# First version of a raw-Bass DLRM top tower: embedding gather, per-sample pairwise interaction and three-layer MLP with hand-written semaphores

A Trainium2 kernel in raw Bass, reviewed for correctness before it was run.

## The reference

~~~python
import numpy as np
import jax
import jax.numpy as jnp
def _softmax(x, axis=-1):
    return jax.nn.softmax(x, axis=axis)
def _gelu(x):
    return jax.nn.gelu(x, approximate=True)
def _silu(x):
    return jax.nn.silu(x)
def _sigmoid(x):
    return jax.nn.sigmoid(x)
def _layernorm(x, axis=-1, eps=1e-05):
    m = jnp.mean(x, axis=axis, keepdims=True)
    v = jnp.var(x, axis=axis, keepdims=True)
    return (x - m) / jnp.sqrt(v + eps)
def _scatter_add(tgt, idx, src, axis=0):
    return tgt.at[idx].add(src)
def _segment_sum(src, seg, n):
    return jax.ops.segment_sum(src, seg, n)
kernel_name = 'mk_dlrm_tower_d1_rec_r8_315771'
def setup_inputs(seed: int=0):
    np.random.seed(seed)
    _w = jnp.asarray
    def _rec_inputs():
        import jax
        import jax.numpy as jnp
        _tk = jax.random.key(seed)
        ids = jnp.stack([jax.random.randint(jax.random.fold_in(_tk, 200 + f), (512,), 0, v, jnp.int32) for f, v in enumerate([12500, 1250, 125000, 12500, 12500, 1250, 1000, 1000, 12500, 1000, 12500, 1250, 12500, 1250, 1000, 12500, 1000, 1000, 1000, 1250, 1250, 12500, 1250, 1250, 1250, 1250])], axis=1)
        tbl_0 = 0.05 * jax.random.normal(jax.random.fold_in(_tk, 500 + 0), (12500, 128), jnp.float32)
        tbl_1 = 0.05 * jax.random.normal(jax.random.fold_in(_tk, 500 + 1), (1250, 128), jnp.float32)
        tbl_2 = 0.05 * jax.random.normal(jax.random.fold_in(_tk, 500 + 2), (125000, 128), jnp.float32)
        tbl_3 = 0.05 * jax.random.normal(jax.random.fold_in(_tk, 500 + 3), (12500, 128), jnp.float32)
        tbl_4 = 0.05 * jax.random.normal(jax.random.fold_in(_tk, 500 + 4), (12500, 128), jnp.float32)
        tbl_5 = 0.05 * jax.random.normal(jax.random.fold_in(_tk, 500 + 5), (1250, 128), jnp.float32)
        tbl_6 = 0.05 * jax.random.normal(jax.random.fold_in(_tk, 500 + 6), (1000, 128), jnp.float32)
        tbl_7 = 0.05 * jax.random.normal(jax.random.fold_in(_tk, 500 + 7), (1000, 128), jnp.float32)
        tbl_8 = 0.05 * jax.random.normal(jax.random.fold_in(_tk, 500 + 8), (12500, 128), jnp.float32)
        tbl_9 = 0.05 * jax.random.normal(jax.random.fold_in(_tk, 500 + 9), (1000, 128), jnp.float32)
        tbl_10 = 0.05 * jax.random.normal(jax.random.fold_in(_tk, 500 + 10), (12500, 128), jnp.float32)
        tbl_11 = 0.05 * jax.random.normal(jax.random.fold_in(_tk, 500 + 11), (1250, 128), jnp.float32)
        tbl_12 = 0.05 * jax.random.normal(jax.random.fold_in(_tk, 500 + 12), (12500, 128), jnp.float32)
        tbl_13 = 0.05 * jax.random.normal(jax.random.fold_in(_tk, 500 + 13), (1250, 128), jnp.float32)
        tbl_14 = 0.05 * jax.random.normal(jax.random.fold_in(_tk, 500 + 14), (1000, 128), jnp.float32)
        tbl_15 = 0.05 * jax.random.normal(jax.random.fold_in(_tk, 500 + 15), (12500, 128), jnp.float32)
        tbl_16 = 0.05 * jax.random.normal(jax.random.fold_in(_tk, 500 + 16), (1000, 128), jnp.float32)
        tbl_17 = 0.05 * jax.random.normal(jax.random.fold_in(_tk, 500 + 17), (1000, 128), jnp.float32)
        tbl_18 = 0.05 * jax.random.normal(jax.random.fold_in(_tk, 500 + 18), (1000, 128), jnp.float32)
        tbl_19 = 0.05 * jax.random.normal(jax.random.fold_in(_tk, 500 + 19), (1250, 128), jnp.float32)
        tbl_20 = 0.05 * jax.random.normal(jax.random.fold_in(_tk, 500 + 20), (1250, 128), jnp.float32)
        tbl_21 = 0.05 * jax.random.normal(jax.random.fold_in(_tk, 500 + 21), (12500, 128), jnp.float32)
        tbl_22 = 0.05 * jax.random.normal(jax.random.fold_in(_tk, 500 + 22), (1250, 128), jnp.float32)
        tbl_23 = 0.05 * jax.random.normal(jax.random.fold_in(_tk, 500 + 23), (1250, 128), jnp.float32)
        tbl_24 = 0.05 * jax.random.normal(jax.random.fold_in(_tk, 500 + 24), (1250, 128), jnp.float32)
        tbl_25 = 0.05 * jax.random.normal(jax.random.fold_in(_tk, 500 + 25), (1250, 128), jnp.float32)
        _rk = jax.random.fold_in(_tk, 7)
        r_dense_features = 7.22013e-05 + 1.00017 * jax.random.normal(jax.random.fold_in(_rk, 101), (512, 128), jnp.float32)
        W_top1 = 0.0456912 * jax.random.normal(jax.random.fold_in(_tk, 801), (479, 512), jnp.float32)
        W_top2 = 0.0441942 * jax.random.normal(jax.random.fold_in(_tk, 802), (512, 256), jnp.float32)
        W_top3 = 0.0625 * jax.random.normal(jax.random.fold_in(_tk, 803), (256, 1), jnp.float32)
        b_top1 = jnp.zeros((512,), jnp.float32)
        b_top2 = jnp.zeros((256,), jnp.float32)
        return (r_dense_features, ids, tbl_0, tbl_1, tbl_2, tbl_3, tbl_4, tbl_5, tbl_6, tbl_7, tbl_8, tbl_9, tbl_10, tbl_11, tbl_12, tbl_13, tbl_14, tbl_15, tbl_16, tbl_17, tbl_18, tbl_19, tbl_20, tbl_21, tbl_22, tbl_23, tbl_24, tbl_25, W_top1, b_top1, W_top2, b_top2, W_top3)
    r_dense_features, ids, tbl_0, tbl_1, tbl_2, tbl_3, tbl_4, tbl_5, tbl_6, tbl_7, tbl_8, tbl_9, tbl_10, tbl_11, tbl_12, tbl_13, tbl_14, tbl_15, tbl_16, tbl_17, tbl_18, tbl_19, tbl_20, tbl_21, tbl_22, tbl_23, tbl_24, tbl_25, W_top1, b_top1, W_top2, b_top2, W_top3 = _rec_inputs()
    def _L0_rec_setup():
        import jax, jax.numpy as jnp
        import numpy as np
        FEATURE_NUM = 27
        key = jax.random.key(seed)
        k1, k2 = jax.random.split(key)
        B, N, D = (8192, FEATURE_NUM - 1, 128)
        dense_features = jax.random.normal(k1, (B, D), dtype=jnp.float32)
        sparse_features = jax.random.normal(k2, (B, N, D), dtype=jnp.float32)
        return {'dense_features': dense_features, 'sparse_features': sparse_features}
    _L0_rec_all = _L0_rec_setup()
    _L0_rec_in = {k: v for k, v in _L0_rec_all.items() if k in ()}
    del _L0_rec_all
    return {'r_dense_features': r_dense_features, 'ids': ids, 'tbl_0': tbl_0, 'tbl_1': tbl_1, 'tbl_2': tbl_2, 'tbl_3': tbl_3, 'tbl_4': tbl_4, 'tbl_5': tbl_5, 'tbl_6': tbl_6, 'tbl_7': tbl_7, 'tbl_8': tbl_8, 'tbl_9': tbl_9, 'tbl_10': tbl_10, 'tbl_11': tbl_11, 'tbl_12': tbl_12, 'tbl_13': tbl_13, 'tbl_14': tbl_14, 'tbl_15': tbl_15, 'tbl_16': tbl_16, 'tbl_17': tbl_17, 'tbl_18': tbl_18, 'tbl_19': tbl_19, 'tbl_20': tbl_20, 'tbl_21': tbl_21, 'tbl_22': tbl_22, 'tbl_23': tbl_23, 'tbl_24': tbl_24, 'tbl_25': tbl_25, 'W_top1': W_top1, 'b_top1': b_top1, 'W_top2': W_top2, 'b_top2': b_top2, 'W_top3': W_top3}
def reference(r_dense_features, ids, tbl_0, tbl_1, tbl_2, tbl_3, tbl_4, tbl_5, tbl_6, tbl_7, tbl_8, tbl_9, tbl_10, tbl_11, tbl_12, tbl_13, tbl_14, tbl_15, tbl_16, tbl_17, tbl_18, tbl_19, tbl_20, tbl_21, tbl_22, tbl_23, tbl_24, tbl_25, W_top1, b_top1, W_top2, b_top2, W_top3):
    import jax
    import jax.numpy as jnp
    def _L0_rec_ref(dense_features, sparse_features):
        import jax, jax.numpy as jnp
        import numpy as np
        FEATURE_NUM = 27
        combined = jnp.concatenate([dense_features[:, None, :], sparse_features], axis=1)
        interactions = jnp.einsum('bfd,bgd->bfg', combined, combined)
        iu, ju = jnp.triu_indices(FEATURE_NUM, k=1)
        return interactions[:, iu, ju]
    e = jnp.stack([tbl_0[ids[:, 0]], tbl_1[ids[:, 1]], tbl_2[ids[:, 2]], tbl_3[ids[:, 3]], tbl_4[ids[:, 4]], tbl_5[ids[:, 5]], tbl_6[ids[:, 6]], tbl_7[ids[:, 7]], tbl_8[ids[:, 8]], tbl_9[ids[:, 9]], tbl_10[ids[:, 10]], tbl_11[ids[:, 11]], tbl_12[ids[:, 12]], tbl_13[ids[:, 13]], tbl_14[ids[:, 14]], tbl_15[ids[:, 15]], tbl_16[ids[:, 16]], tbl_17[ids[:, 17]], tbl_18[ids[:, 18]], tbl_19[ids[:, 19]], tbl_20[ids[:, 20]], tbl_21[ids[:, 21]], tbl_22[ids[:, 22]], tbl_23[ids[:, 23]], tbl_24[ids[:, 24]], tbl_25[ids[:, 25]]], axis=1)
    z = _L0_rec_ref(r_dense_features, e)
    z = z.reshape(z.shape[0], -1)
    h = jnp.concatenate([z, r_dense_features], axis=1)
    h = jnp.maximum(h @ W_top1 + b_top1, 0.0)
    h = jnp.maximum(h @ W_top2 + b_top2, 0.0)
    y = h @ W_top3
    return y
_drawn_inputs = setup_inputs
def setup_inputs(seed=0):
    import zlib
    import numpy as np
    out = dict(_drawn_inputs(seed))
    spreads = {'b_top1': (0.0, 0.1), 'b_top2': (0.0, 0.1)}
    factors = {}
    for name, (base, spread) in spreads.items():
        noise = np.random.default_rng([zlib.crc32(name.encode()), seed]).standard_normal(out[name].shape)
        drawn = base * np.exp(spread * noise) if base else spread * noise
        out[name] = jnp.asarray(drawn.astype(out[name].dtype))
    for name, factor in factors.items():
        out[name] = (out[name] * factor).astype(out[name].dtype)
    return out
~~~

## The kernel

A first version; none has passed the check yet.

The kernel gathers 26 embeddings per sample and transposes every feature to put the embedding dimension on partitions. It forms a 27x27 Gram matrix per sample with column-tiled 32-row matmuls. A VectorE 32x32 block transpose brings each sample's Gram matrix onto its own partition. The 351 distinct pairs are read as 27 cyclic runs of 13, so one strided copy packs them and W_top1's rows are permuted on the host to match. The MLP runs with units on partitions, its bias and ReLU steps split between VectorE and ScalarE, and all ordering is by explicit semaphores.

~~~python
import concourse.bass as bass
from concourse import mybir
from contextlib import ExitStack
def dlrm_tower(nc, ids, dense, tables, w1_pairs, w1_dense, b1, w2, b2, w3, out):
    fp32 = mybir.dt.float32
    ALU = mybir.AluOpType
    ACT = mybir.ActivationFunctionType
    P = 128
    BATCH = out.shape[1]
    TILES = BATCH // P
    D = dense.shape[1]
    NT = len(tables)
    NF = NT + 1
    QUAD = 4
    NQ = -(-NF // QUAD)
    SHIFTS = NF // 2
    PITCH = NF + SHIFTS
    KI = 9
    KP = NF // KI
    H1, H2 = w1_dense.shape[1], w2.shape[1]
    M1, M2 = H1 // P, H2 // P
    BLK = 32
    QUADRANTS = P // BLK
    def quad_features(q):
        return range(QUAD * q, min(QUAD * q + QUAD, NF))
    def quad_samples_sem(q):
        return 16 * sum(1 for f in quad_features(q) if f > 0)
    ctx = ExitStack()
    with ctx:
        def sb(name, shape, dt=fp32):
            return ctx.enter_context(nc.sbuf_tensor(name, shape, dt))
        def ps(name, shape):
            return ctx.enter_context(nc.psum_tensor(name, shape, fp32))
        def sem(name):
            return ctx.enter_context(nc.semaphore(name))
        ids_sb = sb("ids_sb", [P, TILES, NT], mybir.dt.int32)
        emb = sb("emb", [P, TILES, NF, D])
        identity = sb("identity", [P, P])
        feat_t = sb("feat_t", [P, TILES, P * NF + BLK - NF])
        feat_v = feat_t[:, :, 0:P * NF].rearrange("p t (b f) -> p t b f", f=NF)
        pairs = sb("pairs", [P, BLK * PITCH])
        packed = sb("packed", [P, 2, NF * SHIFTS])
        pairs_t = sb("pairs_t", [KI * SHIFTS, TILES, KP, P])
        h1_t = sb("h1_t", [P, TILES, M1, P])
        h2_t = sb("h2_t", [P, TILES, M2, P])
        y_row = sb("y_row", [1, BATCH])
        w1p_sb = sb("w1p_sb", [KI * SHIFTS, KP, H1])
        w1d_sb = sb("w1d_sb", [P, H1])
        w2_sb = sb("w2_sb", [P, M1, H2])
        w3_sb = sb("w3_sb", [P, M2])
        b1_sb = sb("b1_sb", [P, M1])
        b2_sb = sb("b2_sb", [P, M2])
        tr_ps = [ps(f"tr_ps{i}", [P, QUAD, P]) for i in range(2)]
        gram_ps = ps("gram_ps", [P, BLK, BLK])
        h1_ps = [ps(f"h1_ps{i}", [P, QUAD, P]) for i in range(2)]
        y_bank = ps("y_bank", [P, QUAD, P])
        pairs_t_ps = ps("pairs_t_ps", [P, QUAD, P])
        h2_ps = [y_bank[:, 0, :], pairs_t_ps[:, QUAD - 1, :]]
        y_ps = y_bank[0:1, 1, :]
        ids_in = sem("ids_in")
        dense_in = sem("dense_in")
        weights_in = sem("weights_in")
        identity_zero = sem("identity_zero")
        identity_ready = sem("identity_ready")
        tail_zero = sem("tail_zero")
        gathered = [[sem(f"gathered_{t}_{q}") for q in range(NQ)] for t in range(TILES)]
        quad_transposed = sem("quad_transposed")
        quad_copied = [sem("quad_copied_dve"), sem("quad_copied_act")]
        gram_ready = sem("gram_ready")
        pairs_ready = sem("pairs_ready")
        packed_ready = sem("packed_ready")
        pairs_transposed = sem("pairs_transposed")
        pairs_t_ready = sem("pairs_t_ready")
        h1_summed = sem("h1_summed")
        h1_ready = [sem("h1_ready_dve"), sem("h1_ready_act")]
        h2_summed = sem("h2_summed")
        h2_ready = [sem("h2_ready_dve"), sem("h2_ready_act")]
        y_summed = sem("y_summed")
        y_ready = sem("y_ready")
        y_out = sem("y_out")
        block = ctx.enter_context(nc.Block())
        @block.sync
        def _(sp):
            sp.dma_start(ids_sb[:], ids).then_inc(ids_in, 16)
            sp.dma_start(emb[:, :, 0, :], dense.rearrange("(t p) d -> p t d", p=P)).then_inc(dense_in, 16)
            for dst, src in ((w1p_sb[:], w1_pairs), (w1d_sb[:], w1_dense),
                             (w2_sb[:], w2.rearrange("(k p) n -> p k n", p=P)),
                             (b1_sb[:], b1), (b2_sb[:], b2), (w3_sb[:], w3)):
                sp.dma_start(dst, src).then_inc(weights_in, 16)
            sp.wait_ge(y_ready, TILES)
            sp.dma_start(out, y_row[:]).then_inc(y_out, 16)
            sp.wait_ge(y_out, 16)
        @block.gpsimd
        def _(pool):
            nc.gpsimd.memset(feat_t[:, :, P * NF:], 0.0).then_inc(tail_zero, 1)
            nc.gpsimd.memset(identity[:], 0.0).then_inc(identity_zero, 1)
            pool.wait_ge(identity_zero, 1)
            nc.gpsimd.affine_select(out=identity[:], in_=identity[:], compare_op=ALU.not_equal, fill=1.0,
                                    base=0, pattern=[[-1, P]], channel_multiplier=1).then_inc(identity_ready, 1)
            pool.wait_ge(ids_in, 16)
            for t in range(TILES):
                for q in range(NQ):
                    for f in quad_features(q):
                        if f > 0:
                            pool.indirect_dma_start(
                                emb[:, t, f, :], None, tables[f - 1],
                                bass.IndirectOffsetOnAxis(ap=ids_sb[:, t, f - 1:f], axis=0),
                            ).then_inc(gathered[t][q], 16)
        def copy_quad(eng, copy, n):
            t, q = divmod(n, NQ)
            fs = quad_features(q)
            eng.wait_ge(quad_transposed, n + 1)
            copy(feat_v[:, t, :, fs[0]:fs[-1] + 1].rearrange("p b f -> p f b"),
                 tr_ps[n % 2][:, 0:len(fs), :]).then_inc(quad_copied[n % 2], 1)
        @block.vector
        def _(dve):
            def mlp_steps(t):
                dve.wait_ge(pairs_transposed, t + 1)
                nc.vector.tensor_copy(pairs_t[:, t, :, :], pairs_t_ps[0:KI * SHIFTS, 0:KP, :]).then_inc(
                    pairs_t_ready, 1)
                for m in range(0, M1, 2):
                    if t == 0 and m == 0:
                        dve.wait_ge(weights_in, 96)
                    dve.wait_ge(h1_summed, M1 * t + m + 1)
                    nc.vector.tensor_scalar(h1_t[:, t, m, :], h1_ps[m % 2][:, m // 2, :], b1_sb[:, m:m + 1], 0.0,
                                            ALU.add, ALU.max).then_inc(h1_ready[0], 1)
                dve.wait_ge(h2_summed, M2 * t + 1)
                nc.vector.tensor_scalar(h2_t[:, t, 0, :], h2_ps[0], b2_sb[:, 0:1], 0.0,
                                        ALU.add, ALU.max).then_inc(h2_ready[0], 1)
                dve.wait_ge(y_summed, t + 1)
                nc.vector.tensor_copy(y_row[:, t * P:(t + 1) * P], y_ps).then_inc(y_ready, 1)
            for t in range(TILES):
                for n in range(t * NQ, (t + 1) * NQ):
                    if n % 2 == 0:
                        copy_quad(dve, nc.vector.tensor_copy, n)
                dve.wait_ge(gram_ready, t + 1)
                if t >= 1:
                    dve.wait_ge(packed_ready, t)
                by_j = gram_ps[:].rearrange("p g j -> p j g")
                to_j = pairs[:].rearrange("p (i j) -> p j i", j=PITCH)
                nc.vector.transpose(to_j[:, 1:NF, :], by_j[:, 1:NF, :])
                nc.vector.transpose(to_j[:, NF:PITCH, :], by_j[:, 0:SHIFTS, :]).then_inc(pairs_ready, 1)
                dve.wait_ge(pairs_ready, t + 1)
                if t >= 2:
                    dve.wait_ge(pairs_transposed, t - 1)
                rows = pairs[:, 1:1 + NF * (PITCH + 1)].rearrange("p (i s) -> p i s", i=NF)
                nc.vector.tensor_copy(packed[:, t % 2, :].rearrange("p (i s) -> p i s", i=NF),
                                      rows[:, :, 0:SHIFTS]).then_inc(packed_ready, 1)
                mlp_steps(t)
        @block.scalar
        def _(act):
            act.wait_ge(weights_in, 96)
            for t in range(TILES):
                for n in range(t * NQ, (t + 1) * NQ):
                    if n % 2 == 1:
                        copy_quad(act, nc.scalar.copy, n)
                for m in range(1, M1, 2):
                    act.wait_ge(h1_summed, M1 * t + m + 1)
                    nc.scalar.activation(h1_t[:, t, m, :], h1_ps[m % 2][:, m // 2, :], ACT.Relu,
                                         bias=b1_sb[:, m:m + 1]).then_inc(h1_ready[1], 1)
                act.wait_ge(h2_summed, M2 * t + 2)
                nc.scalar.activation(h2_t[:, t, 1, :], h2_ps[1], ACT.Relu,
                                     bias=b2_sb[:, 1:2]).then_inc(h2_ready[1], 1)
        @block.tensor
        def _(pe):
            pe.wait_ge(identity_ready, 1)
            pe.wait_ge(dense_in, 16)
            pe.wait_ge(tail_zero, 1)
            for t in range(TILES):
                for n in range(t * NQ, (t + 1) * NQ):
                    q = n - t * NQ
                    pe.wait_ge(gathered[t][q], quad_samples_sem(q))
                    if n >= 2:
                        pe.wait_ge(quad_copied[n % 2], n // 2)
                    for k, f in enumerate(quad_features(q)):
                        last = nc.tensor.transpose(tr_ps[n % 2][:, k, :], emb[:, t, f, :], identity[:])
                    last.then_inc(quad_transposed, 1)
                n = (t + 1) * NQ
                pe.wait_ge(quad_copied[0], (n + 1) // 2)
                pe.wait_ge(quad_copied[1], n // 2)
                if t >= 1:
                    pe.wait_ge(pairs_ready, t)
                for g in range(BLK):
                    for c in range(QUADRANTS):
                        at = (BLK * c + g) * NF
                        last = nc.tensor.matmul(gram_ps[BLK * c:BLK * (c + 1), g, 0:NF],
                                                feat_t[:, t, at:at + BLK], feat_t[:, t, at:at + NF],
                                                start=True, stop=True)
                last.then_inc(gram_ready, 1)
                pe.wait_ge(packed_ready, t + 1)
                if t >= 1:
                    pe.wait_ge(h2_ready[1], t)
                for k in range(KP):
                    last = nc.tensor.transpose(pairs_t_ps[0:KI * SHIFTS, k, :],
                                               packed[:, t % 2, KI * SHIFTS * k:KI * SHIFTS * (k + 1)],
                                               identity[:])
                last.then_inc(pairs_transposed, 1)
                if t == 0:
                    pe.wait_ge(weights_in, 96)
                pe.wait_ge(pairs_t_ready, t + 1)
                for m in range(M1):
                    if t >= 1 or m >= 2:
                        pe.wait_ge(h1_ready[m % 2], (M1 // 2) * t + m // 2)
                    units = slice(m * P, (m + 1) * P)
                    nc.tensor.matmul(h1_ps[m % 2][:, m // 2, :], w1d_sb[:, units], feat_v[:, t, :, 0],
                                     start=True, stop=False)
                    for k in range(KP):
                        last = nc.tensor.matmul(h1_ps[m % 2][:, m // 2, :], w1p_sb[:, k, units], pairs_t[:, t, k, :],
                                                start=False, stop=(k == KP - 1))
                    last.then_inc(h1_summed, 1)
                for m in range(M2):
                    if t >= 1 and m == 0:
                        pe.wait_ge(y_ready, t)
                    for k in range(M1):
                        if m == 0:
                            pe.wait_ge(h1_ready[k % 2], (M1 // 2) * t + k // 2 + 1)
                        last = nc.tensor.matmul(h2_ps[m], w2_sb[:, k, m * P:(m + 1) * P], h1_t[:, t, k, :],
                                                start=(k == 0), stop=(k == M1 - 1))
                    last.then_inc(h2_summed, 1)
                for k in range(M2):
                    pe.wait_ge(h2_ready[k], t + 1)
                    last = nc.tensor.matmul(y_ps, w3_sb[:, k:k + 1], h2_t[:, t, k, :],
                                            start=(k == 0), stop=(k == M2 - 1))
                last.then_inc(y_summed, 1)
_TABLES = 26
_FEATURES = _TABLES + 1
def _pair_rows():
    import numpy as _np
    row = {}
    for a in range(_FEATURES):
        for b in range(a + 1, _FEATURES):
            row[a, b] = len(row)
    rows = [row[min(i, (i + s) % _FEATURES), max(i, (i + s) % _FEATURES)]
            for i in range(_FEATURES) for s in range(1, _FEATURES // 2 + 1)]
    return _np.array(rows)
def kernel(**inputs):
    import numpy as _np
    import concourse.bacc as _bacc
    from concourse import mybir as _mybir
    from concourse.bass_utils import run_bass_kernel_spmd as _run
    ids = _np.asarray(inputs["ids"])
    w1 = _np.asarray(inputs["W_top1"])
    batch = ids.shape[0]
    rows = _pair_rows()
    laid_out = {
        "ids": ids.reshape(batch // 128, 128, _TABLES).transpose(1, 0, 2),
        "dense": _np.asarray(inputs["r_dense_features"]),
        "w1_pairs": w1[rows].reshape(3, len(rows) // 3, -1).transpose(1, 0, 2),
        "w1_dense": w1[len(rows):],
        "b1": _np.asarray(inputs["b_top1"]).reshape(-1, 128).T,
        "w2": _np.asarray(inputs["W_top2"]),
        "b2": _np.asarray(inputs["b_top2"]).reshape(-1, 128).T,
        "w3": _np.asarray(inputs["W_top3"]).reshape(-1, 128).T,
    }
    for f in range(_TABLES):
        laid_out[f"tbl_{f}"] = _np.asarray(inputs[f"tbl_{f}"])
    nc = _bacc.Bacc("TRN2", target_bir_lowering=False, num_devices=1)
    arrays, aps = {}, {}
    for name, a in laid_out.items():
        a = _np.ascontiguousarray(a)
        arrays[f"in_{name}_dram"] = a
        aps[name] = nc.dram_tensor(f"in_{name}_dram", a.shape, _mybir.dt.from_np(a.dtype),
                                   kind="ExternalInput").ap()
    out = nc.dram_tensor("out_dram", (1, batch), _mybir.dt.float32, kind="ExternalOutput").ap()
    dlrm_tower(nc, aps["ids"], aps["dense"], [aps[f"tbl_{f}"] for f in range(_TABLES)],
               aps["w1_pairs"], aps["w1_dense"], aps["b1"], aps["w2"], aps["b2"], aps["w3"], out)
    r = _run(nc, [arrays], core_ids=[0])
    return r.results[0]["out_dram"].reshape(batch, 1)
~~~

## The check

The check is the build for the chip, then a run in the instruction-level simulator with its race detector on. The run must end, and the outputs must be finite and agree with the reference within bounds. The ways it can end:

A. it passes
B. a data race: two accesses to the same memory (SBUF, PSUM or DRAM) that nothing orders, a PSUM bank conflict among them
C. a semaphore race: a wait that different increments can meet, or an increment or clear that is not ordered with a wait and can change what the wait sees
D. deadlock or hang: instructions wait on each other for ever, whether the build finds the cycle, the simulator stops, or the run times out
E. NaN or inf turns up in an output or on the way
F. wrong values: finite, but they differ from the reference by more than the check allows
G. a read of memory that was never written or still holds another tile's data, or an access out of bounds
H. the build refuses the kernel: no space, an operand or instruction that the hardware rules do not allow, or a check of the builder such as low-precision accumulation
I. the chip stops the program with an error

## The review, before the run

**Sizes.** TILES=4, NF=27, NQ=7, SHIFTS=13, PITCH=40, KI=9, KP=3, M1=4, M2=2. PSUM holds two `tr_ps` (2 banks), `gram_ps` at 4 KiB (2), two `h1_ps` (2), `y_bank` and `pairs_t_ps`. That is exactly 8 banks, each tensor a whole number of banks. SBUF comes to about 150 KiB per partition, which fits. There are about 50 semaphores.

**Interaction layout.** `at:at + BLK` for sample 127 ends at 3429+32 = 3461, the exact row length. The last 5 columns are zeroed by Pool, and PE waits on `tail_zero`. For other samples, rows 27..31 hold products with the next sample, which are finite and unused.

The block transpose puts G[i, x mod 27] at `pairs[b, 40*i + x]` for x = 1..39. The view starting at column 1 with row length 41 reads x = i+1..i+13, at most 39. Column x = 0 is never written and never read. With 27 odd, shifts 1..13 cover each unordered pair once, and `_pair_rows` uses the same order. `reshape(3, 117, -1)` matches the three 117-column chunks of `packed`. `w1[351:]` is the dense part, as in the reference.

**Transpose banks.** PE writes `tr_ps[n % 2]` after `quad_copied[n % 2] >= n // 2`, which counts every earlier quad in that bank. VectorE takes even n and ScalarE odd n, so each semaphore has one incrementing engine. Before the Gram step the waits are (n+1)//2 and n//2: 4/3, 7/7, 11/10, 14/14 over the four tiles, all correct. The two engines write interleaved but disjoint columns of `feat_t`.

**Gather.** Each `gathered[t][q]` is awaited only at its full total, 48 for q = 0 and 6 and 64 otherwise. `weights_in` is awaited at 96, which is six DMAs. No partial count on a shared DMA semaphore is used.

**Gram, pairs, packed.** PE rewrites `gram_ps` after `pairs_ready >= t`. VectorE waits on its own `pairs_ready` before reading `pairs`, and on `packed_ready >= t` before overwriting it. `packed[t % 2]` is reused after `pairs_transposed >= t - 1`, which is tile t-2.

**MLP banks.**
- `h1_ps[m % 2]` holds m and m+2. PE waits `h1_ready[m % 2] >= 2*t + m // 2`, so no write enters a bank still being read. The earlier group in that bank is complete before the next `start=True` clears its written-bits.
- `h2_ps[0]` and `y_ps` share `y_bank`. The y matmul waits `h2_ready[0]`, and the next h2 waits `y_ready >= t`.
- `h2_ps[1]` sits in the `pairs_t_ps` bank. PE has passed `pairs_t_ready >= t + 1` before writing it, and waits `h2_ready[1] >= t` before the next pair transposes.

**Hang.** Within a tile the chain is linear: quads, Gram, pairs, packed, pair transpose, h1, h2, y. VectorE's m = 0 is released before PE needs it for m = 2, and ScalarE's m = 1 before m = 3. `y_ready` reaches 4 for the final store. No cycle found.

**Uninitialised reads.** Gram columns 27..31 are never read. All 128 partitions of the read columns are written, because M = 32 in each quadrant. `pairs_t` and `w1p_sb` are used on 117 partitions only.

**Numerics.** Everything is fp32. Biases are per-partition scalars on the unit axis, and ReLU is add-then-max on VectorE or `Relu` with bias on ScalarE.

**Least trust.** Two builder questions remain. The Gram matmul writes at start partitions 0/32/64/96 without naming a tile position. The Trainium skill's page "TensorE: Matmul & The Clock Gate" lists 96 as a legal column tile set by the output's start partition, so this should be accepted. `nc.vector.transpose` gets 3-D strided fp32 patterns, one side in PSUM across two banks. The innermost run is 32, so the blocks line up with j if free dimensions are flattened. A race detector that used bounding ranges would also object to the interleaved `feat_t` writes, but an exact one would not.

Chances: A 0.68, B 0.08, C 0.03, D 0.02, E 0.01, F 0.05, G 0.02, H 0.10, I 0.01.

Forecast: A

## The result

The version passed the check.

## Why

The run shows only that the build, the race detector and the value comparison were all satisfied. The reasons below come from the code; none was tested by leaving a part out.

**Gram rows through the block transpose.** Each Gram matmul uses `feat_t[:, t, at:at + BLK]` as its stationary operand: 32 columns, although a sample has 27 features. That writes all 32 partitions of the quadrant, so `nc.vector.transpose` never meets an unwritten row. Rows 27 to 31 hold finite products with the next sample's features. For sample 127 they hold products with the zeroed tail, which PE awaits by `pe.wait_ge(tail_zero, 1)`. A 27-column stationary operand would have left five partitions per quadrant unwritten, and the transpose would have read them (not run).

**The cyclic view.** After the transposes, `pairs` holds G[i, x mod 27] at 40*i + x for x from 1 to 39. The view `pairs[:, 1:1 + NF * (PITCH + 1)]` has rows of 41, so entry s of row i lies at 40*i + (i + 1 + s). The largest x is 26 + 13 = 39, the last column written. Rows of 40 would have read shifts that disagree with `_pair_rows`: wrong values, and no race (not run).

**One increment for several instructions.** Only the second transpose carries `.then_inc(pairs_ready, 1)`, and each PE group increments on `last`. This covers the earlier instructions because VectorE's queue is a strict FIFO and PE completes its matmuls in program order. VectorE still waits on its own `pairs_ready` before the packed copy, which a same-engine read after a write needs.

**Transpose banks.** `pe.wait_ge(quad_copied[n % 2], n // 2)` asks for every earlier copy of the same parity. Before the Gram step the counts are `(n + 1) // 2` and `n // 2`. With seven quads per tile, a tile begins on an even n or an odd n in turn, so a fixed four and three per tile would miscount: after two tiles the true totals are 7 and 7, where a fixed split gives 8 and 6. Waiting for 8 on the first semaphore at that point would hang, because PE has not yet issued a fifteenth quad (not run).

**Shared banks in the MLP.**
- `h1_ps[0]` is read by VectorE and `h1_ps[1]` by ScalarE. The wait for `(M1 // 2) * t + m // 2` keeps PE out of a bank until its last read is done.
- `h2_ps[0]` shares `y_bank` with `y_ps`. The y matmul waits `h2_ready[0]`, and the next tile's h2 waits `y_ready`.
- `h2_ps[1]` is the fourth slot of the `pairs_t_ps` bank. PE has passed `pairs_t_ready >= t + 1` before writing it, and `pe.wait_ge(h2_ready[1], t)` stands before the next pair transposes. That last wait is redundant here: the previous tile's y matmul already waited `h2_ready[1]` for the same count, and the odd quad copies of the new tile, which PE awaits before the Gram step, follow that read in ScalarE's queue. The bytes are disjoint, so an unordered write there would conflict in the bank only (not run).
- In every bank one accumulation group ends before the next `start=True`.

**DMA counts.** Each `gathered[t][q]` is awaited at its full total, 48 or 64, and `weights_in` at all 96. No partial total is taken as proof that one particular transfer landed.

**Not settled.** The wait on `pairs_transposed` before reusing `packed` looks redundant, because `mlp_steps` of the previous tile has already waited for a higher count. The margin by which the values agreed is not shown. Acceptance of the interleaved `feat_t` writes fits exact tracking of accesses, but the pass alone does not show how the detector tracks them.

## On a chip

By the skill page "Debugging Trainium Hangs", too many descriptors for the Pool queue's SBUF carveout can hang a chip. The code issues 104 indirect gathers (4 tiles of 26 tables) with no wait between them, and nothing shown says whether that many fit. Speed and fp32 matmul accuracy on a chip are likewise not shown.

## The review in hindsight

The forecast was right. The deciding step was to work out the two layouts with numbers instead of taking them on trust: "The view starting at column 1 with row length 41 reads x = i+1..i+13, at most 39", and the matching observation that all read Gram partitions are written "because M = 32 in each quadrant". Together they close the wrong-value and uninitialised-read cases of the interaction layout. The running totals 4/3, 7/7, 11/10, 14/14 close the parity count, where a fixed split would have gone wrong.

One gap is real. The review says VectorE waits on `pairs_ready` before reading `pairs`, but not that the first of the two transposes has no increment, so the wait covers it only through VectorE's in-order queue. The same holds for every PE group that increments on `last`. The conclusion stands, but that step was left unstated.

The two builder questions it left open, the column tile at partition 96 and the 3-D strided transpose out of PSUM, were answered by the pass: both were accepted.

## What to carry to other kernels

When a block transpose reads PSUM, check that the matmul wrote every row and column of the blocks, padding included, and work out the largest index of any skewed view over the result. When tensors share a PSUM bank, order the accesses of different engines by bank and not by byte range, because the chip raises a collision when two engines are in one bank and quadrant at once, even at disjoint columns. When work alternates between two engines and the count per trip is odd, compute each semaphore's running total over all trips, and not a fixed number per trip.
